# Layer-0 expert weight build: load signalling for its last chunks, and the interleaving of its adds with attention and the routing tables

A Trainium2 kernel in raw Bass, reviewed for correctness before it was run.

## The reference

~~~python
import numpy as np
import jax
import jax.numpy as jnp
def _softmax(x, axis=-1):
    return jax.nn.softmax(x, axis=axis)
def _gelu(x):
    return jax.nn.gelu(x, approximate=True)
def _silu(x):
    return jax.nn.silu(x)
def _sigmoid(x):
    return jax.nn.sigmoid(x)
def _layernorm(x, axis=-1, eps=1e-05):
    m = jnp.mean(x, axis=axis, keepdims=True)
    v = jnp.var(x, axis=axis, keepdims=True)
    return (x - m) / jnp.sqrt(v + eps)
def _scatter_add(tgt, idx, src, axis=0):
    return tgt.at[idx].add(src)
def _segment_sum(src, seg, n):
    return jax.ops.segment_sum(src, seg, n)
kernel_name = 'mk_adaln_ffn_d2_seqx_r4_59dd1c'
def setup_inputs(seed: int=0):
    np.random.seed(seed)
    _w = jnp.asarray
    def _rec_inputs():
        import jax
        import jax.numpy as jnp
        _rk = jax.random.key(seed)
        x = -0.003407 + 1.001 * jax.random.normal(jax.random.fold_in(_rk, 1), (8, 256, 512), jnp.float32)
        _lenS = 256 - jax.random.randint(jax.random.fold_in(_rk, 7), (8,), 0, max(1, 256 // 4) + 1, jnp.int32)
        _lenS2 = 256 - jax.random.randint(jax.random.fold_in(_rk, 8), (8,), 0, max(1, 256 // 4) + 1, jnp.int32)
        itok_Bx257_0_4111 = jax.random.randint(jax.random.fold_in(_rk, 11), (8, 257), 0, 1028, jnp.int32)
        itok_B_37_3939 = jax.random.randint(jax.random.fold_in(_rk, 12), (8,), 37, 985, jnp.int32)
        itok_B_0_6 = jax.random.randint(jax.random.fold_in(_rk, 13), (8,), 0, 7, jnp.int32)
        return (x, itok_Bx257_0_4111, itok_B_37_3939, itok_B_0_6)
    x, itok_Bx257_0_4111, itok_B_37_3939, itok_B_0_6 = _rec_inputs()
    def _L0_cond_setup():
        import jax, jax.numpy as jnp
        import numpy as np
        H, G, HD = (8, 4, 64)
        GSZ = H // G
        BLOCK = 16
        WINDOW = 256
        SCALE = 256.0 ** (-0.5)
        EPS = 1e-06
        THETA = 10000.0
        B, T, D = (16, 4, 512)
        NBLK = 257
        def _rms(x, scale):
            var = jnp.mean(x * x, axis=-1, keepdims=True)
            return x * jax.lax.rsqrt(var + EPS) * (1.0 + scale)
        def _rope(x, pos):
            half = HD // 2
            inv = 1.0 / THETA ** (jnp.arange(half, dtype=jnp.float32) / half)
            ang = pos[:, :, None].astype(jnp.float32) * inv
            cos = jnp.cos(ang)[:, None, :, :]
            sin = jnp.sin(ang)[:, None, :, :]
            x1, x2 = (x[..., :half], x[..., half:])
            return jnp.concatenate([x1 * cos - x2 * sin, x2 * cos + x1 * sin], axis=-1)
        key = jax.random.key(seed)
        ks = jax.random.split(key, 10)
        inv_d = 1.0 / np.sqrt(D)
        return {'x': jax.random.normal(ks[0], (B, T, D), jnp.float32), 'Wq': jax.random.normal(ks[1], (H * HD, D), jnp.float32) * inv_d, 'Wk': jax.random.normal(ks[2], (G * HD, D), jnp.float32) * inv_d, 'Wv': jax.random.normal(ks[3], (G * HD, D), jnp.float32) * inv_d, 'Wo': jax.random.normal(ks[4], (D, H * HD), jnp.float32) * inv_d, 'q_norm_scale': jax.random.normal(ks[5], (HD,), jnp.float32) * 0.02, 'k_norm_scale': jax.random.normal(ks[6], (HD,), jnp.float32) * 0.02, 'k_blocks': jax.random.normal(ks[7], (B * NBLK, G, BLOCK, HD), jnp.float32), 'v_blocks': jax.random.normal(ks[8], (B * NBLK, G, BLOCK, HD), jnp.float32), 'block_tables': jnp.arange(B * NBLK, dtype=jnp.int32).reshape(B, NBLK), 'kv_lens': jax.random.randint(ks[9], (B,), 0, 1024, dtype=jnp.int32)}
    _L0_cond_all = _L0_cond_setup()
    _L0_cond_in = {k: v for k, v in _L0_cond_all.items() if k in ('Wq', 'Wk', 'Wv', 'Wo', 'q_norm_scale', 'k_norm_scale', 'k_blocks', 'v_blocks')}
    del _L0_cond_all
    def _L0_ffn_setup():
        import jax, jax.numpy as jnp
        import numpy as np
        TOP_K = 2
        key = jax.random.key(seed)
        ks = jax.random.split(key, 7)
        B, S, H = (2, 512, 512)
        E, A, NS = (8, 64, 4096)
        x = jax.random.normal(ks[0], (B, S, H), jnp.float32)
        gate_w = jax.random.normal(ks[1], (E, H), jnp.float32) * 0.01
        W = jax.random.normal(ks[2], (H, H), jnp.float32) * 0.02
        atoms = jax.random.normal(ks[3], (A, NS), jnp.float32) * 0.02
        expert_atom_weights = jax.random.normal(ks[4], (E, A), jnp.float32) * 0.1
        importance = jax.random.normal(ks[5], (E, NS), jnp.float32) * 0.1
        mask_idx = jax.random.randint(ks[6], (NS,), 0, H * H, jnp.int32)
        return dict(x=x, gate_w=gate_w, W=W, atoms=atoms, expert_atom_weights=expert_atom_weights, importance=importance, mask_idx=mask_idx)
    _L0_ffn_all = _L0_ffn_setup()
    _L0_ffn_in = {k: v for k, v in _L0_ffn_all.items() if k in ('gate_w', 'W', 'atoms', 'expert_atom_weights', 'importance', 'mask_idx')}
    del _L0_ffn_all
    def _L1_cond_setup():
        import jax, jax.numpy as jnp
        import numpy as np
        B, T, D_IN, D_OUT = (16, 512, 512, 512)
        N_ADAPTERS, RANK = (8, 16)
        key = jax.random.key(seed)
        k_x, k_w, k_a, k_b, k_s, k_idx = jax.random.split(key, 6)
        x = jax.random.normal(k_x, (B, T, D_IN), dtype=jnp.float32)
        W = jax.random.normal(k_w, (D_OUT, D_IN), dtype=jnp.float32) * (1.0 / np.sqrt(D_IN))
        A = jax.random.normal(k_a, (N_ADAPTERS, RANK, D_IN), dtype=jnp.float32) * 0.02
        Bm = jax.random.normal(k_b, (N_ADAPTERS, D_OUT, RANK), dtype=jnp.float32) * 0.02
        scalings = jnp.ones((N_ADAPTERS,), dtype=jnp.float32)
        adapter_idx = jax.random.randint(k_idx, (B,), 0, N_ADAPTERS, dtype=jnp.int32)
        return {'x': x, 'W': W, 'A': A, 'Bm': Bm, 'scalings': scalings, 'adapter_idx': adapter_idx}
    _L1_cond_all = _L1_cond_setup()
    _L1_cond_in = {k: v for k, v in _L1_cond_all.items() if k in ('W', 'A', 'Bm', 'scalings')}
    del _L1_cond_all
    def _L1_ffn_setup():
        import jax, jax.numpy as jnp
        import numpy as np
        NUM_EXPERTS = 8
        HIDDEN = 512
        INTER = 512
        TOP_K = 2
        key = jax.random.key(seed)
        ks = jax.random.split(key, 7)
        hidden_states = jax.random.normal(ks[0], (4, 512, HIDDEN), dtype=jnp.float32)
        gate_w = jax.random.normal(ks[1], (HIDDEN, NUM_EXPERTS), dtype=jnp.float32) * 0.02
        fc1_w = jax.random.normal(ks[2], (NUM_EXPERTS, HIDDEN, INTER), dtype=jnp.float32) * 0.02
        fc1_b = jnp.zeros((NUM_EXPERTS, INTER), dtype=jnp.float32)
        fc2_w = jax.random.normal(ks[3], (NUM_EXPERTS, INTER, HIDDEN), dtype=jnp.float32) * 0.02
        fc2_b = jnp.zeros((NUM_EXPERTS, HIDDEN), dtype=jnp.float32)
        alpha = jax.random.normal(ks[4], (NUM_EXPERTS,), dtype=jnp.float32)
        return {'hidden_states': hidden_states, 'gate_w': gate_w, 'fc1_w': fc1_w, 'fc1_b': fc1_b, 'fc2_w': fc2_w, 'fc2_b': fc2_b, 'alpha': alpha}
    _L1_ffn_all = _L1_ffn_setup()
    _L1_ffn_in = {k: v for k, v in _L1_ffn_all.items() if k in ('gate_w', 'fc1_w', 'fc1_b', 'fc2_w', 'fc2_b', 'alpha')}
    del _L1_ffn_all
    return {'x': x, 'itok_Bx257_0_4111': itok_Bx257_0_4111, 'itok_B_37_3939': itok_B_37_3939, 'itok_B_0_6': itok_B_0_6, 'L0_cond_Wq': _L0_cond_in['Wq'], 'L0_cond_Wk': _L0_cond_in['Wk'], 'L0_cond_Wv': _L0_cond_in['Wv'], 'L0_cond_Wo': _L0_cond_in['Wo'], 'L0_cond_q_norm_scale': _L0_cond_in['q_norm_scale'], 'L0_cond_k_norm_scale': _L0_cond_in['k_norm_scale'], 'L0_cond_k_blocks': _L0_cond_in['k_blocks'], 'L0_cond_v_blocks': _L0_cond_in['v_blocks'], 'L0_ffn_gate_w': _L0_ffn_in['gate_w'], 'L0_ffn_W': _L0_ffn_in['W'], 'L0_ffn_atoms': _L0_ffn_in['atoms'], 'L0_ffn_expert_atom_weights': _L0_ffn_in['expert_atom_weights'], 'L0_ffn_importance': _L0_ffn_in['importance'], 'L0_ffn_mask_idx': _L0_ffn_in['mask_idx'], 'L1_cond_W': _L1_cond_in['W'], 'L1_cond_A': _L1_cond_in['A'], 'L1_cond_Bm': _L1_cond_in['Bm'], 'L1_cond_scalings': _L1_cond_in['scalings'], 'L1_ffn_gate_w': _L1_ffn_in['gate_w'], 'L1_ffn_fc1_w': _L1_ffn_in['fc1_w'], 'L1_ffn_fc1_b': _L1_ffn_in['fc1_b'], 'L1_ffn_fc2_w': _L1_ffn_in['fc2_w'], 'L1_ffn_fc2_b': _L1_ffn_in['fc2_b'], 'L1_ffn_alpha': _L1_ffn_in['alpha']}
def reference(x, itok_Bx257_0_4111, itok_B_37_3939, itok_B_0_6, L0_cond_Wq, L0_cond_Wk, L0_cond_Wv, L0_cond_Wo, L0_cond_q_norm_scale, L0_cond_k_norm_scale, L0_cond_k_blocks, L0_cond_v_blocks, L0_ffn_gate_w, L0_ffn_W, L0_ffn_atoms, L0_ffn_expert_atom_weights, L0_ffn_importance, L0_ffn_mask_idx, L1_cond_W, L1_cond_A, L1_cond_Bm, L1_cond_scalings, L1_ffn_gate_w, L1_ffn_fc1_w, L1_ffn_fc1_b, L1_ffn_fc2_w, L1_ffn_fc2_b, L1_ffn_alpha):
    import jax
    import jax.numpy as jnp
    def _L0_cond_ref(x, Wq, Wk, Wv, Wo, q_norm_scale, k_norm_scale, k_blocks, v_blocks, block_tables, kv_lens):
        import jax, jax.numpy as jnp
        import numpy as np
        H, G, HD = (8, 4, 64)
        GSZ = H // G
        BLOCK = 16
        WINDOW = 256
        SCALE = 256.0 ** (-0.5)
        EPS = 1e-06
        THETA = 10000.0
        B, T, D = (16, 4, 512)
        NBLK = 257
        def _rms(x, scale):
            var = jnp.mean(x * x, axis=-1, keepdims=True)
            return x * jax.lax.rsqrt(var + EPS) * (1.0 + scale)
        def _rope(x, pos):
            half = HD // 2
            inv = 1.0 / THETA ** (jnp.arange(half, dtype=jnp.float32) / half)
            ang = pos[:, :, None].astype(jnp.float32) * inv
            cos = jnp.cos(ang)[:, None, :, :]
            sin = jnp.sin(ang)[:, None, :, :]
            x1, x2 = (x[..., :half], x[..., half:])
            return jnp.concatenate([x1 * cos - x2 * sin, x2 * cos + x1 * sin], axis=-1)
        Bx, Tx, _ = x.shape
        q = jnp.einsum('btd,od->bto', x, Wq).reshape(Bx, Tx, H, HD).transpose(0, 2, 1, 3)
        k = jnp.einsum('btd,od->bto', x, Wk).reshape(Bx, Tx, G, HD).transpose(0, 2, 1, 3)
        v = jnp.einsum('btd,od->bto', x, Wv).reshape(Bx, Tx, G, HD).transpose(0, 2, 1, 3)
        q = _rms(q, q_norm_scale)
        k = _rms(k, k_norm_scale)
        pos = kv_lens[:, None] + jnp.arange(Tx, dtype=jnp.int32)
        q = _rope(q, pos)
        k = _rope(k, pos)
        slot = pos // BLOCK
        off = pos % BLOCK
        blk = jnp.take_along_axis(block_tables, slot, axis=1)
        k_blocks = k_blocks.at[blk, :, off, :].set(k.transpose(0, 2, 1, 3))
        v_blocks = v_blocks.at[blk, :, off, :].set(v.transpose(0, 2, 1, 3))
        k_all = k_blocks[block_tables].transpose(0, 2, 1, 3, 4).reshape(Bx, G, -1, HD)
        v_all = v_blocks[block_tables].transpose(0, 2, 1, 3, 4).reshape(Bx, G, -1, HD)
        S = k_all.shape[2]
        qg = q.reshape(Bx, G, GSZ, Tx, HD)
        scores = jnp.einsum('bghtd,bgsd->bghts', qg, k_all) * SCALE
        kpos = jnp.arange(S, dtype=jnp.int32)
        allowed = (kpos[None, None, :] <= pos[:, :, None]) & (kpos[None, None, :] > pos[:, :, None] - WINDOW)
        scores = jnp.where(allowed[:, None, None, :, :], scores, -jnp.inf)
        p = jax.nn.softmax(scores, axis=-1)
        o = jnp.einsum('bghts,bgsd->bghtd', p, v_all).reshape(Bx, H, Tx, HD)
        o = o.transpose(0, 2, 1, 3).reshape(Bx, Tx, H * HD)
        return jnp.einsum('bto,do->btd', o, Wo)
    def _L0_ffn_ref(x, gate_w, W, atoms, expert_atom_weights, importance, mask_idx):
        import jax, jax.numpy as jnp
        import numpy as np
        TOP_K = 2
        B, S, H = x.shape
        xt = x.reshape(-1, H)
        logits = jnp.clip(xt @ gate_w.T, -50.0, 50.0)
        top_w, top_idx = jax.lax.top_k(logits, TOP_K)
        rw = jax.nn.softmax(top_w, axis=-1)
        deltas = jax.nn.softmax(expert_atom_weights, axis=-1) @ atoms
        weighted = deltas * jax.nn.sigmoid(importance)
        rows = mask_idx // H
        cols = mask_idx % H
        vals = jnp.einsum('tk,tks->ts', rw, weighted[top_idx])
        xg = xt[:, cols]
        contrib = jax.ops.segment_sum((xg * vals).T, rows, num_segments=H)
        out = xt @ W.T + contrib.T
        return out.reshape(B, S, H)
    def _L1_cond_ref(x, W, A, Bm, scalings, adapter_idx):
        import jax, jax.numpy as jnp
        import numpy as np
        B, T, D_IN, D_OUT = (16, 512, 512, 512)
        N_ADAPTERS, RANK = (8, 16)
        H = jnp.einsum('btd,od->bto', x, W)
        A_b = A[adapter_idx]
        B_b = Bm[adapter_idx]
        s_b = scalings[adapter_idx]
        xa = jnp.einsum('btd,brd->btr', x, A_b)
        delta = jnp.einsum('btr,bor->bto', xa, B_b)
        delta = jax.lax.stop_gradient(delta * s_b[:, None, None])
        return H + delta
    def _L1_ffn_ref(hidden_states, gate_w, fc1_w, fc1_b, fc2_w, fc2_b, alpha):
        import jax, jax.numpy as jnp
        import numpy as np
        NUM_EXPERTS = 8
        HIDDEN = 512
        INTER = 512
        TOP_K = 2
        B, S, H = hidden_states.shape
        x = hidden_states.reshape(-1, H)
        probs = jax.nn.softmax(x @ gate_w, axis=-1)
        gate_score, gate_idx = jax.lax.top_k(probs, TOP_K)
        gate_score = gate_score / jnp.sum(gate_score, axis=-1, keepdims=True)
        onehot = jax.nn.one_hot(gate_idx, NUM_EXPERTS, dtype=x.dtype)
        combine = jnp.einsum('tk,tke->te', gate_score, onehot) * alpha[None, :]
        h = jnp.einsum('th,ehi->eti', x, fc1_w) + fc1_b[:, None, :]
        h = jax.nn.gelu(h, approximate=False)
        y = jnp.einsum('eti,eih->eth', h, fc2_w) + fc2_b[:, None, :]
        out = jnp.einsum('eth,te->th', y, combine)
        return out.reshape(B, S, H)
    x = x + _L0_ffn_ref(_L0_cond_ref(x, L0_cond_Wq, L0_cond_Wk, L0_cond_Wv, L0_cond_Wo, L0_cond_q_norm_scale, L0_cond_k_norm_scale, L0_cond_k_blocks, L0_cond_v_blocks, itok_Bx257_0_4111, itok_B_37_3939), L0_ffn_gate_w, L0_ffn_W, L0_ffn_atoms, L0_ffn_expert_atom_weights, L0_ffn_importance, L0_ffn_mask_idx)
    x = x + _L1_ffn_ref(_L1_cond_ref(x, L1_cond_W, L1_cond_A, L1_cond_Bm, L1_cond_scalings, itok_B_0_6), L1_ffn_gate_w, L1_ffn_fc1_w, L1_ffn_fc1_b, L1_ffn_fc2_w, L1_ffn_fc2_b, L1_ffn_alpha)
    return x
_drawn_inputs = setup_inputs
def setup_inputs(seed=0):
    import zlib
    import numpy as np
    out = dict(_drawn_inputs(seed))
    spreads = {'L1_cond_scalings': (1.0, 0.6), 'L1_ffn_fc1_b': (0.0, 0.408), 'L1_ffn_fc2_b': (0.0, 0.1)}
    factors = {'L0_cond_Wq': 3.057,
     'L0_cond_Wk': 19.862,
     'L0_cond_q_norm_scale': 8.0,
     'L0_cond_k_norm_scale': 64.0,
     'L0_cond_k_blocks': 4.105,
     'L0_ffn_gate_w': 37.903,
     'L0_ffn_atoms': 25.087,
     'L0_ffn_expert_atom_weights': 37.31,
     'L0_ffn_importance': 56.304,
     'L1_cond_A': 3.047,
     'L1_cond_Bm': 3.445,
     'L0_cond_Wv': 3.22}
    for name, (base, spread) in spreads.items():
        noise = np.random.default_rng([zlib.crc32(name.encode()), seed]).standard_normal(out[name].shape)
        drawn = base * np.exp(spread * noise) if base else spread * noise
        out[name] = jnp.asarray(drawn.astype(out[name].dtype))
    for name, factor in factors.items():
        out[name] = (out[name] * factor).astype(out[name].dtype)
    return out
~~~

## The kernel before

This version passed the check below.

Parts that the change does not touch are left out, as marked.

~~~python
import itertools
import numpy as np
import concourse.bass as bass
from concourse import mybir
from contextlib import ExitStack
F32 = mybir.dt.float32
BF16 = mybir.dt.bfloat16
I32 = mybir.dt.int32
ALU = mybir.AluOpType
ACT = mybir.ActivationFunctionType
AX = mybir.AxisListType.X
P = 128
NB, T, D = 8, 256, 512
N = NB * T
NT = N // P
KC = D // P
NH, NG, HD = 8, 4, 64
BLK, NBLK = 16, 257
NPHYS = 16 * NBLK
SEQ = BLK * NBLK
WIN = 256
NJ = 2 * WIN
NC = NJ // P
KW = WIN + P
SB = NJ // BLK + 1
SW = T // BLK + 1
SCALE = 256.0 ** -0.5
RMS_EPS = 1e-6
THETA = 10000.0
NE = 8
NS = 4096
ST = NS // P
NTILE = (2 * N + NE * (P - 1)) // P
PAIRS = (NTILE + 1) // 2
FULL = 24
EARLY, SEEN = 8, 4
FP, REST = FULL // 2, NTILE - FULL
BOTH, LAST = (0, 1), tuple(range(NTILE - 2 * (PAIRS - 1)))
REGION = N + P
ROWS = NE * REGION + NE * P
CELLS = D * D
MW = 3
DX = D + 4
DG = D + NE
RANK = 16
BIG = 1e30
KD = NG * HD
HEADS = (0, 2, 1, 3, 4, 6, 5, 7)
# ... lines 49 to 58 left out
def program(nc, d):
    ctx = ExitStack()
    with ctx:
        def sb(name, shape, dt=F32):
            return ctx.enter_context(nc.sbuf_tensor(name, shape, dt))
        def sem(name):
            return ctx.enter_context(nc.semaphore(name))
# ... lines 66 to 119 left out
        stage = [words(R2, 10752 + 1024 * s, [1024]) for s in range(2)]
        tail = [words(R2, 1024 * n, [1024]) for n in range(5)]
        w_o = words(R4, 0, [KC, DG])
        w0_t = words(R4, KC * DG, [KC, D])
# ... lines 124 to 249 left out
        ps = ctx.enter_context(nc.psum_tensor("ps", [P, 8, 512], F32))
        rows_d = nc.dram_tensor("rows", [ROWS, DX], F32, kind="Internal").ap()
# ... lines 252 to 260 left out
        S = {}
        for name in ("rope_d gain_d p0_dma table_d imp_d mask_d atoms_d w_kv w_q raw_dma consts zero_ok rope_in rope_r idx_ok idx_n eaw_in imp_s eaw_ok mark_in mark_ok "
                     "delta wgt_ok eqa cell_ok pre_w pre_c b1_p zdone r_end zrows mscat bk bc e_in e_lg e_row "
                     "s_dot s_mx s_exp s_sc s_pt s_pe s_pv s_ot m_done att_w kv_mm kv_sq kv_nr rst step p1r p1o o_p1 qt_ps qt_sb kt_ps kt_sb q_ss q_nw q_rp xq "
                     "r_sel r_slot r_ok q_ok l_f l_ex l_mt k_mt r_l r_lexp acc_z m_tail xs_sc x2_e x2_sc r_early w5 w1_ok b1_d fc1_d fc2_d c_rt c_rtc").split():
            S[name] = sem(name)
        S2 = {}
        for name in ("mstage kvd kvc "
                     "l_tx l_xt l_mm l_ye l_st k_in k_tx k_xt k_w k_m1 k_hg k_m2 k_ye k_yb k_st k_b2 "
                     "c_in c_x1 c_tx c_xt c_xa c_xe c_h c_x2 c_g c_st").split():
            S2[name] = sem2(name)
        S4 = {name: [sem(f"{name}_{i}") for i in range(4)] for name in ("x_in", "p1k", "l_in")}
        def wait(eng, semaphore, value):
            if not isinstance(value, int) or value > 0:
                eng.wait_ge(semaphore, value)
        USES = {"open": ("p0",),
# ... lines 277 to 280 left out
        NO, NF, NM, NL = (len(USES[k]) for k in ("open", "first", "mid", "last"))
        def uses(B):
            kind = "open" if B < 0 else "first" if B == 0 else "mid" if B < NB - 1 else "last" if B < NB else "after"
            base = 0 if B < 0 else NO if B == 0 else NO + NF + NM * (min(B, NB - 1) - 1) + (NL if B == NB else 0)
            return {x: base + n for n, x in enumerate(USES[kind])}
        def periods(eng, period):
# ... lines 287 to 295 left out
        def _(sp):
# ... lines 297 to 335 left out
                if t == 1:
                    sp.dma_start(raw_wo, d["wo"].rearrange(chunked, p=P)).then_inc(S["raw_dma"], 16)
                if t == 2:
                    sp.dma_start(raw_w1, d["w1"].rearrange(chunked, p=P)).then_inc(S["raw_dma"], 16)
                if t == 3:
                    sp.dma_start(raw_b, d["b_o"].rearrange(chunked, p=P)).then_inc(S["raw_dma"], 16)
                if t in (4, 5):
                    x = t - 4
                    sp.dma_start(atoms[64 * x:64 * x + 64, :], d["atoms"][:, NS // 2 * x:NS // 2 * (x + 1)]).then_inc(S["atoms_d"], 16)
                if t == 6:
                    sp.dma_start(mask_bc, d["mask_idx"].partition_broadcast(P)).then_inc(S["mask_d"], 16)
                if t in (8, 10):
                    zero_cells(t // 2 - 4)
            a0, x0, a1 = (d[n].rearrange("(c p a) n -> c p (a n)", c=NB, p=P) for n in ("acc0", "x", "acc1"))
            mst = d["m_buf"][0:CELLS, :].rearrange("(k p r) e -> p k (r e)", k=KC, p=P)
            def fetch_m(m):
                sp.dma_start(stage[m % 2], mst[:, KC - 1 - m // 4, 1024 * (m % 4):1024 * (m % 4 + 1)]).then_inc(S2["mstage"][m % 2], 16)
            sp.wait_ge(S["o_p1"], 1)
            load_q(1)
            sp.wait_ge(S["s_dot"], 1)
            sp.wait_ge(S["pre_w"], 1)
            for k in range(KC):
                for x in range(2):
                    row = HD * (4 * (k // 2) + 2 * x + k % 2)
                    sp.dma_start(w_o[HD * x:HD * (x + 1), k, 0:D], d["wo_t"][row:row + HD, :]).then_inc(S["att_w"], 16)
            sp.dma_start(w0_t, d["w0_t"].rearrange(chunked, p=P)).then_inc(S["att_w"], 16)
            for n in range(2, 8):
                zero_cells(n)
            sp.dma_start(d["m_buf"][CELLS:CELLS + P, :], zero[:, 0:NE]).then_inc(S["zdone"], 16)
            fetch_of = {4: (0, 1), 5: (2, 3), 6: (4, 5, 6), 7: (7, 8, 9, 10)}
            for b in range(NB):
                if b == 4:
                    sp.wait_ge(S["mscat"], 16 * ST)
                for m in fetch_of.get(b, ())[0:1 if b == 5 else 9]:
                    wait(sp, S["m_done"], m - 1)
                    fetch_m(m)
                if b + 2 < NB:
                    sp.wait_ge(S["bk"], uses(b)["p1"] + 1)
                    load_q(b + 2)
                for m in fetch_of.get(b, ())[1:] if b == 5 else ():
                    sp.wait_ge(S["m_done"], m - 1)
                    fetch_m(m)
                sp.wait_ge(S["s_pv"], 4 * b + 2)
                for c in (b, b + 1) if b == 6 else (b,) if b < 6 else ():
                    sp.dma_start(a0[c], x0[c]).then_inc(S["acc_z"], 16)
                    sp.dma_start(a1[c], zero[:, 0:T // P * D]).then_inc(S["acc_z"], 16)
                if b in (1, 2):
                    e = 4 * (b - 1)
                    sp.dma_start(xs_end[:, e:e + 4, :], zero[:, 0:DX].unsqueeze(1).broadcast_to([P, 4, DX])).then_inc(S["zdone"], 16)
            sp.wait_ge(S["s_dot"], 16 * NB)
            for m in range(11, 16):
                sp.dma_start(tail[m - 11], mst[:, KC - 1 - m // 4, 1024 * (m % 4):1024 * (m % 4 + 1)]).then_inc(S["m_tail"], 16)
            def rows_of(t, slots=BOTH):
                return [sp.value_load(row_i[0:1, bass.ds(t + s, 1)], min_val=0, max_val=ROWS - P) for s in slots]
            def fetch(row, b, load):
                sp.dma_start(xs_in[b], rows_d[bass.ds(row, P), :]).then_inc(load, 16)
            def rows0(i, b, slots=BOTH):
                rows = rows_of(2 * i + 4, slots)
                sp.wait_ge(S["l_mt"], i + 1)
                for s in slots:
                    sp.wait_ge(S2["l_tx"][s], i + 1)
                    fetch(rows[s], b + s, S4["l_in"][b + s])
            def fetch1(rows, slots=BOTH):
                for s in slots:
                    sp.dma_start(rows_in[s], rows_d[bass.ds(rows[s], P), :]).then_inc(S2["k_in"][s], 16)
            def rows1(i, slots=BOTH):
                rows = rows_of(2 * i + 2, slots)
                sp.wait_ge(S["k_mt"], i + 1)
                for s in slots:
                    sp.wait_ge(S2["k_tx"][s], i + 1)
                fetch1(rows, slots)
            b2_v = d["b2"].rearrange("(e n) -> e n", n=D)
            def biases(i, slots=BOTH):
                for s in slots:
                    e = sp.value_load(ex_i[0:1, bass.ds(2 * i + s, 1)], min_val=0, max_val=NE - 1)
                    wait(sp, S2["k_yb"][s], i)
                    sp.dma_start(b2_row[s], b2_v[bass.ds(e, 1), :].broadcast_to([P, D])).then_inc(S2["k_b2"][s], 16)
            sp.wait_ge(S["r_ok"], 1)
            for t in (0, 2):
                rows = rows_of(t)
                sp.wait_ge(S["xs_sc"], 32 * NT)
                for s in BOTH:
                    fetch(rows[s], t + s, S4["l_in"][t + s])
            zero_ends(sp, 1, range(NE // 2))
            with sp.Fori(0, FP // 2 - 1) as h:
                rows0(2 * h, 0)
                rows0(2 * h + 1, 2)
            sp.wait_ge(S["q_ok"], 1)
            sp.wait_ge(S["zrows"], 16 * NE)
            with sp.Fori(FP // 2 - 1, PAIRS // 2 - 2) as h:
                rows0(2 * h, 0)
                rows0(2 * h + 1, 2)
            rows0(PAIRS - 4, 0)
            rows0(PAIRS - 3, 2, LAST)
            acc_v = [d[f"acc{x}"].rearrange("(t p) n -> p t n", p=P) for x in range(2)]
            out_v = d["out"].rearrange("(t p) n -> p t n", p=P)
            def load_sums(t, s):
                sp.dma_start(x_row[s], acc_v[0][:, t, :]).then_inc(S2["c_in"][s], 16)
                sp.dma_start(y1[s], acc_v[1][:, t, :]).then_inc(S2["c_in"][s], 16)
            for s in range(2):
                sp.wait_ge(S2["l_st"][s], 16 * ((NTILE + 1 - s) // 2))
            for s in range(2):
                load_sums(s, s)
# ... lines 439 to 472 left out
        def _(po):
# ... lines 474 to 501 left out
            def step(ins):
                n = next(root_steps)
                ins.then_inc(S["step"], 1)
                po.wait_ge(S["step"], n)
# ... lines 506 to 528 left out
            def new_rows(b):
                po.wait_ge(S["idx_n"], 1 if b < 2 else 2 if b < 5 else 3)
                for c in (2, 3):
                    col = c * NB + b
# ... lines 533 to 603 left out
            def accumulate(sums, rows, made, stored):
                for t in range(NTILE):
                    s = t % 2
                    if t and sums[0] is sums[1]:
                        po.wait_ge(stored[1 - s], 16 * ((t + 1) // 2))
                    elif t > 1:
# ... lines 610 to 618 left out
            for b in range(NB):
# ... lines 620 to 622 left out
                for t in (2 * b, 2 * b + 1):
                    for c in range(2):
                        send(x2_rows, t, c, S["x2_e" if b < SEEN else "x2_sc"])
            for s in range(2):
                po.wait_ge(S2["c_st"][s], 16 * (NT // 2))
# ... lines 628 to 631 left out
        def _(pe):
            def chunks(out, lhs, rhs, first=True, last=True):
                for k in range(KC):
                    m = pe.matmul(out, lhs(k), rhs(k), start=(k == 0 and first), stop=(k == KC - 1 and last))
                return m
            def turn4(out, src):
# ... lines 638 to 694 left out
            def half(x, b):
                lo, hi = (0, D // 2) if x[0] == "a" else (D // 2, DG)
                return chunks(ps[:, b, 0:hi - lo], lambda k: o_t[int(x[1]) % 2][:, k, :], lambda k: w_o[:, k, lo:hi])
            def project(at, x, outs):
# ... lines 699 to 727 left out
            def period(B, s, mid, first, last):
# ... lines 729 to 754 left out
                if first:
                    cell_sums(at, 0)
                else:
                    project(at, "a1", 2 * B)
                turn_pair(B, 2)
# ... lines 760 to 765 left out
                if first:
                    cell_sums(at, 1)
                else:
                    project(at, "h1", 2 * B)
                turn_pair(B, 5)
# ... lines 771 to 863 left out
            def linear(i, first, more):
                for s in range(2):
                    pe.wait_ge(S2["c_xt"][s], i + 1)
                    wait(pe, S2["c_xe"][s], i)
                    if s == 1 and not first:
                        wait(pe, S["c_rtc"], i - 1)
                    chunks(ps[:, 2 + s, 0:P], lambda k: lora_a[:, k, :], lambda k: x1_t[s][:, k, :]).then_inc(S2["c_xa"][s], 1)
                for s in range(2):
                    wait(pe, S2["c_x2"][s], i)
                    chunks(ps[:, 4 + s, 0:D // 2], lambda k: x1_t[s][:, k, :], lambda k: w1_t[:, k, 0:D // 2], last=False)
                    if s == 1 and not first:
                        pe.wait_ge(S2["c_xe"][1], i + 1)
                        count1(i, 3, P)
# ... lines 877 to 892 left out
            def layer1(i, now, after):
                es = [pe.value_load(ex_i[0:1, bass.ds(2 * i + s, 1)], min_val=0, max_val=NE - 1) for s in now]
                begins = isinstance(i, int) and i == 0
                for s in now:
                    if begins and s == 1:
                        pe.wait_ge(S2["c_x2"][1], NT // 2)
                        count1(NT // 2, 5, D // 2)
# ... lines 900 to 930 left out
        def _(ac):
# ... lines 932 to 967 left out
            def copy_bank(b, dst):
                return ac.activation(dst, ps[:, b, :] if len(dst.shape) == 2 else ps[:, b, :].rearrange("p (a b) -> p a b", b=P),
                                     ACT.Copy)
            def squares_of(t, b):
# ... lines 972 to 1005 left out
            def period(B, s, mid, first, last):
# ... lines 1007 to 1020 left out
                if not first:
                    o_out(B - 1, 1, uses(B - 1)["h1"] + 1 if B > 1 else 0)
                expo(B, 4)
                expo(B, 5)
# ... lines 1025 to 1039 left out
                evac_pair(B, 5)
                o_out(B, 0, at["h0"] + 1 if not first else 0)
                expo(B, 13)
                if not last:
# ... lines 1044 to 1117 left out
            def outs(i, more=True):
                for s in range(2):
                    x2_out(i, s)
                    if more:
                        turned(i + 1, s)
                    if s == 0 and (not isinstance(i, int) or i > 0):
                        soft(i - 1)
                ac.drain()
# ... lines 1126 to 1172 left out
        def _(ve):
            TT, TS, CP = ve.tensor_tensor, ve.tensor_scalar, ve.tensor_copy
# ... lines 1175 to 1353 left out
            def rope_q(t, part=(0, 1)):
                if 0 in part:
                    ve.wait_ge(S["q_ss"], t + 1)
                    last = rope(ps[:, 2 if t == 1 else 0, :], rq_a, rq_b, tabq_a, tabq_b, NH, t)
                    if t != 1:
                        last.then_inc(S["bc"], 1)
# ... lines 1360 to 1372 left out
            index = index_work()
            next(index)
            for n in range(NT // 2):
                for x in range(2):
                    rope_k(2 * n + x)
                if n in (0, 1, 2, 3, 4):
                    next(index)
                if n in (2, 4):
                    next(index)
                if n == 5:
                    tables(0, tabq_a, tabq_b)
# ... lines 1384 to 1406 left out
                ve.drain()
                TT(ms_f[:], ms_f[:], dup[:], ALU.mult)
                ve.drain()
                TT(cell_f[:], cell_f[:], ms_f[:], ALU.add)
                ve.drain()
                CP(cell_i[:], cell_f[:])
                ve.drain().then_inc(S["cell_ok"], 1)
            bk, bc = S["bk"], S["bc"]
            def outside(B):
                TS(beyond, jrow[:], neg_len[:, bass.ds(B, 1)], None, ALU.is_lt)
                ve.drain()
                ve.scalar_tensor_tensor(beyond, jrow[:], room[:, bass.ds(B, 1)], beyond, ALU.is_ge, ALU.max)
                ve.drain()
            def build_mask(qt):
                ve.drain()
                ve.scalar_tensor_tensor(mask[:, qt, :], beyond[:, qt * P:qt * P + KW], -BIG, band[:], ALU.mult, ALU.min)
                ve.drain()
            def tops(B, *heads):
                for u in heads:
                    if u == 0:
                        ve.wait_ge(S["q_nw"], B + 1)
                        ve.memset(junk_a[:, 0:1], 0.0)
                    wait(ve, S["s_dot"], 16 * B + u + 1)
                    ve.memset(junk[:, u:u + 1], 0.0)
                    if 16 * B + u - 3 > 0:
                        wait(ve, S["s_exp"], 16 * B + u - 3)
                        ve.memset(junk[:, 16 + u:17 + u], 0.0)
                    ve.tensor_tensor_reduce(out=msk_s[u % 4], in0=ps[:, 2 + u % 4, 0:KW], in1=mask[:, u // NH, :],
                                            scale=q_scale[:, B % 2, u:u + 1], scalar=3e38, op0=ALU.add, op1=ALU.min,
                                            accum_out=nmx[:, u:u + 1]).then_inc(S["s_mx"], 1)
            def scale(B, j):
                v = 2 * j
                wait(ve, S["s_exp"], 16 * B + v + 2)
                ve.reciprocal(rsum[:, v % NH:v % NH + 2], sums[:, v:v + 2])
                ve.drain()
                for u in (v, v + 1):
                    TS(prob[u % 4], prob[u % 4], rsum[:, u % NH:u % NH + 1], None, ALU.mult).then_inc(S["s_sc"], 1)
            def row_high(at, x, t, half):
                wait(ve, bk, at[x] + 1)
                CP(a_rows[:, t, D // 2:D], ps[:, 0, 0:D // 2])
                TS(lg[:, half, :], ps[:, 0, D // 2:DG - D // 2], 50.0, -50.0, ALU.min, ALU.max).then_inc(bc, 1)
            def stage_of(m):
                return stage[m % 2] if m < 11 else tail[m - 11]
            def add_cells():
                for m in range(16):
                    k, r = KC - 1 - m // 4, P * (m % 4)
                    for q in range(2):
                        if q == 0:
                            if m == 12:
                                ve.wait_ge(S["acc_z"], 32 * NB)
                                ve.drain()
                            if m < 11:
                                ve.wait_ge(S2["mstage"][m % 2], 16 * (m // 2 + 1))
                            else:
                                ve.wait_ge(S["m_tail"], 16 * 5)
                        e = slice(4 * q, 4 * q + 4)
                        add = TT(m_w[:, k, e, r:r + P], stage_of(m).rearrange("p (r e) -> p e r", e=NE)[:, e],
                                 w0_t[:, k, r:r + P].unsqueeze(1).broadcast_to([P, 4, P]), ALU.add)
                        if q == 1:
                            add.then_inc(S["m_done"], 1)
                        yield
            def b3(a):
                return a.unsqueeze(2).broadcast_to([P, 2, NE])
            def rb(a):
                return a.unsqueeze(1).broadcast_to([P, 2, NE])
            def choose(layer):
                ve.drain()
                src = lg
                for c in range(2):
                    oh = chosen_e[:, c]
                    red(best2[:, c, :], src[:])
                    ve.drain()
                    if c == 1:
                        gap = TT(diff[:], best2[:, 1, :], best2[:, 0, :], ALU.subtract)
                        if layer == 1:
                            gap.then_inc(S["r_l"], 1)
                    for t in range(2):
                        ve.scalar_tensor_tensor(t1[:, t, :], src[:, t, :], best2[:, c, t:t + 1], rev[:], ALU.is_equal, ALU.mult)
                    ve.drain()
                    red(rr[:, c, :], t1[:])
                    ve.drain()
                    TT(oh, rb(rev[:]), b3(rr[:, c, :]), ALU.is_equal)
                    ve.drain()
                    if c == 0:
                        yield
                        ve.scalar_tensor_tensor(t2[:].rearrange(flat), oh.rearrange(flat), -BIG, lg[:].rearrange(flat),
                                                ALU.mult, ALU.add)
                        ve.drain()
                        src = t2
                TT(selb16[:], chosen_e[:, 0], chosen_e[:, 1], ALU.add).then_inc(S["r_sel"], 1)
                yield
                if layer == 1:
                    TT(t3.rearrange("p c t e -> p (c t) e"), chosen_e[:].rearrange("p c t e -> p (c t) e"),
                       alpha_bc[:].unsqueeze(1).broadcast_to([P, 4, NE]), ALU.mult)
                    ve.drain()
                    red(al[:].rearrange("p c t -> p (c t)"), t3.rearrange("p c t e -> p (c t) e"), ALU.add)
                    ve.drain()
            def place(rows, t, layer, pre, tot_b, done):
                ve.drain()
                TT(t1[:], pre.rearrange("p (t e) -> p t e", e=NE), rb(run[:]), ALU.add)
                CP(t2[:], tot_b.rearrange("p (t e) -> p t e", e=NE)).then_inc(*done)
                ve.drain()
                TT(t1[:, 1, :], t1[:, 1, :], t2[:, 0, :], ALU.add)
                TT(run[:], run[:], t2[:, 0, :], ALU.add)
                if layer == 1:
                    TS(rs2[:], ew[:, 0, :], 1.0, None, ALU.add)
# ... lines 1513 to 1526 left out
                if layer == 0:
                    CP(rows[:, bass.ds(t, 2), D + 1], diff[:])
                else:
                    TT(rows[:, bass.ds(t, 2), D + 1:D + 3].rearrange("p t c -> p c t"), best2[:], al[:], ALU.mult)
                ve.drain().then_inc(S["r_slot"], 1)
# ... lines 1532 to 1553 left out
            def early():
# ... lines 1555 to 1577 left out
                yield
            def tiles(layer):
                lo = EARLY * layer
                ex, exf = ex_c[:, 0:FULL - lo], ex_f[:, 0:FULL - lo]
                ve.drain()
                step(TT(n_row, run[:], base if layer else region0[:], ALU.subtract))
                full_tiles(n_full, n_row)
                u = ends_of(n_full, ntf[0], ntf[1])
                if layer:
                    TS(seg_end[:, 0:NE], u[:], float(lo), None, ALU.add)
                    step(ve.scalar_tensor_tensor(ntf[3][:], n_full, -float(P), span, ALU.mult, ALU.add))
                else:
                    CP(seg_end[:, 0:NE], u[:])
                    step(TS(ntf[3][:], n_full, -float(P), float(REGION), ALU.mult, ALU.add))
# ... lines 1592 to 1594 left out
                step(red(exf, ex[:, :, 0:NE - 1], ALU.add))
                CP(ex_i[:, lo:FULL], exf)
                TS(ex_r[:, lo:FULL], exf, -1.0, float(NE), ALU.mult, ALU.add)
                step(TT(ex, ex, ntf[3][:].unsqueeze(1).broadcast_to(shape), ALU.mult))
                step(red(exf, ex, ALU.add))
                step(ve.scalar_tensor_tensor(exf, iof[:, lo:FULL], float(P), exf, ALU.mult, ALU.add))
                if layer:
                    TS(row_i[:, lo:FULL], exf, base[:, 0:1], -float(P * lo), ALU.add, ALU.add)
                else:
                    CP(row_i[:, lo:FULL], exf)
                ve.drain().then_inc(S["r_ok"], 1)
                yield
                step(ve.scalar_tensor_tensor(n_row, n_full, -float(P), n_row, ALU.mult, ALU.add))
                step(TS(n_part, n_row, 0.0, None, ALU.is_gt))
                u = ends_of(n_part, ntf[0], ntf[1])
                TS(seg_end[:, NE:2 * NE], u[:], seg_end[:, NE - 1:NE], None, ALU.add)
                step(ve.scalar_tensor_tensor(n_gap, n_part, -float(P), ntf[3][:], ALU.mult, ALU.add))
                CP(seg_gap[:, 0:NE - 1], ntf[3][:, 0:NE - 1])
                step(ve.scalar_tensor_tensor(seg_gap[:, NE - 1:NE], n_full[:, 0:1], float(P), ntf[3][:, NE - 1:NE],
                                             ALU.mult, ALU.add))
                if layer:
                    TS(seg_gap[:, NE - 1:NE], seg_gap[:, NE - 1:NE], base[:, 0:1], -float(NE * REGION), ALU.add, ALU.add)
                else:
                    TS(seg_gap[:, NE - 1:NE], seg_gap[:, NE - 1:NE], -float(NE * REGION), None, ALU.add)
                ve.scalar_tensor_tensor(seg_gap[:, NE:2 * NE - 1], n_full[:, 1:NE], float(P), n_gap[:, 0:NE - 1],
                                        ALU.mult, ALU.add)
                CP(seg_gap[:, 2 * NE - 1:2 * NE], n_gap[:, NE - 1:NE])
                step(ve.memset(seg_e, 1.0))
                ve.memset(seg_e[:, NE - 1:NE], 1.0 - NE)
                step(ve.memset(seg_e[:, 2 * NE - 1:2 * NE], 0.0))
                c, w = rest_c[layer], rest_m[layer]
                shape = [P, REST, 2 * NE]
                step(TT(c, seg_end.unsqueeze(1).broadcast_to(shape), tile_io[:].unsqueeze(2).broadcast_to(shape), ALU.is_le))
                step(TT(w, c, seg_e.unsqueeze(1).broadcast_to(shape), ALU.mult))
                step(red(ex_f[:, 0:REST], w, ALU.add))
                CP(ex_i[:, FULL:], ex_f[:, 0:REST])
                TS(ex_r[:, FULL:NTILE], ex_f[:, 0:REST], -1.0, float(NE), ALU.mult, ALU.add)
                step(TT(w, c, seg_gap.unsqueeze(1).broadcast_to(shape), ALU.mult))
                step(red(ex_f[:, 0:REST], w, ALU.add))
                step(ve.scalar_tensor_tensor(ex_f[:, 0:REST], tile_io[:], float(P), ex_f[:, 0:REST], ALU.mult, ALU.add))
                if layer:
                    TS(row_i[:, FULL:], ex_f[:, 0:REST], base[:, 0:1], -float(P * lo), ALU.add, ALU.add)
                else:
                    CP(row_i[:, FULL:], ex_f[:, 0:REST])
                ve.drain().then_inc(S["q_ok"], 1)
                CP(run[:], region0[:])
                yield
            adds = add_cells()
            def between(B, n):
                if B == 0 and n < 4 or B in (1, 2) and n in (1, 3):
                    next(index)
                if B in (5, 6):
                    next(adds, None)
                if B == 7:
                    next(adds, None)
                    next(adds, None)
            def period(B, s, mid, first, last):
                at = uses(B)
                between(B, 0)
                tops(B, 0)
                build_mask(1)
                tops(B, 1)
                between(B, 1)
                tops(B, 2, 3)
                if not first:
                    row_high(at, "h0", 2 * B - 2, 0)
                tops(B, 4)
                if not last:
                    outside(B + 1)
                scale(B, 0)
                tops(B, 5)
                scale(B, 1)
                tops(B, 6, 7)
                between(B, 2)
                if not last:
                    rope_q(2 * B + 2, (0,))
                    build_mask(0)
                tops(B, 8)
                scale(B, 2)
                if not last:
                    rope_q(2 * B + 2, (1,))
                tops(B, 9)
                between(B, 3)
                if first:
                    take_cells(0)
                tops(B, 10, 11)
                scale(B, 3)
                scale(B, 4)
                tops(B, 12, 13)
                between(B, 4)
                if not last:
                    rope_q(2 * B + 3, (0,))
                tops(B, 14, 15)
                scale(B, 5)
                if not last:
                    rope_q(2 * B + 3, (1,))
                if first:
                    take_cells(1)
                    move_cells()
                else:
                    row_high(at, "h1", 2 * B - 1, 1)
                if B in (1, 2):
                    mark(a_rows, 0 if B == 1 else 4, 4 if B == 1 else NT)
                if B == 2:
                    ve.memset(ex_r, 0.0)
                if not first:
                    for _ in choose(0):
                        pass
                scale(B, 6)
                if not first:
                    for _ in place0(at, 2 * B - 2):
                        pass
                scale(B, 7)
                if last:
                    wait(ve, bk, at["a2"] + 1)
                    CP(a_rows[:, 2 * B, 0:D // 2], ps[:, 0, 0:D // 2]).then_inc(bc, 1)
            def mark(rows, r0, r1):
                TS(rows[:, r0:r1, D], iof[:, r0:r1], float(P), 1.0, ALU.mult, ALU.add)
                ve.drain()
                TS(rows[:, r0:r1, D], rows[:, r0:r1, D], part[:, 0:1], None, ALU.add)
                ve.memset(rows[:, r0:r1, D + 2], 0.0)
                ve.drain()
            ve.wait_ge(S["consts"], 2)
            TS(region0[:], iof[:, 0:NE], float(REGION), None, ALU.mult)
            TS(band[:], band[:], -BIG, None, ALU.mult)
            ve.drain()
            CP(run[:], region0[:])
            for s in range(4):
                ve.wait_ge(S4["p1k"][s], 16 * (NT // 4))
                ve.memset(junk[:, 6 + s:7 + s], 0.0)
            rope_q(0)
            rope_q(1)
            outside(0)
            build_mask(0)
            sparse_eq(4, 8)
            cell_weights()
            periods(ve, period)
            at = uses(NB)
            for _ in range(2):
                next(adds, None)
            row_high(at, "h2", NT - 2, 0)
            for _ in range(3):
                next(adds, None)
            ve.wait_ge(S["e_in"], 1)
            TS(lg[:, 1, :], ps[:, 2, D // 2:DG - D // 2], 50.0, -50.0, ALU.min, ALU.max).then_inc(S["e_lg"], 1)
            for _ in choose(0):
                pass
            for _ in place0(at, NT - 2):
                pass
            ends()
            for _ in tiles(0):
                pass
            for _ in adds:
                pass
            ve.wait_ge(S["xs_sc"], 32 * NT)
            def take_meta(x, load, landed, slots, taken):
                for s in slots:
                    ve.wait_ge(load[s], landed)
                    CP(meta[:, s, :], x[s][:, D:DX])
                ve.drain().then_inc(taken, 1)
            def meta0(h, b, slots):
                take_meta(xs_in[b:b + 2], S4["l_in"][b:b + 2], 16 * h + 16, slots, S["l_mt"])
            def meta1(i, slots):
                take_meta(rows_in, S2["k_in"], 16 * i + 16, slots, S["k_mt"])
            def tokens(i, test):
                TS(tok_f[:], meta[:, :, 0], 0.0, float(4 * N), ALU.is_equal, ALU.mult)
                TT(rank[:], meta[:, :, 3], ex_r[:, bass.ds(2 * i, 2)], test)
                ve.drain()
                ve.scalar_tensor_tensor(tok_f[:], tok_f[:], -1.0, meta[:, :, 0], ALU.add, ALU.add)
            def layer0(h, odd, slots, after):
                i = 2 * h + odd
                tokens(i, ALU.not_equal)
                CP(ew_in[:, :, 0], meta[:, :, 1])
                TT(ew_in[:, :, 1], rank[:], meta[:, :, 1], ALU.mult)
                ve.drain().then_inc(S["l_f"], 1)
                if after:
                    meta0(h + odd, 2 - 2 * odd, after)
                ve.wait_ge(S["l_ex"], i + 1)
                TS(w_row[:], ew[:, :, 0], 1.0, None, ALU.add)
                ve.drain()
                ve.reciprocal(w_row[:], w_row[:])
                ve.drain()
                TT(w_row[:], w_row[:], ew[:, :, 1], ALU.mult)
                ve.drain()
                for s in slots:
                    wait(ve, S2["l_st"][s], 16 * i)
                    CP(tok_i[:, s:s + 1], tok_f[:, s:s + 1])
                    ve.wait_ge(S2["l_mm"][s], i + 1)
                    TS(y_sb[s], ps[:, 2 + s, :], w_row[:, s:s + 1], None, ALU.mult).then_inc(S2["l_ye"][s], 1)
                ve.drain()
            meta0(0, 0, BOTH)
            mark(x2_rows, 0, NT)
            with ve.Fori(0, PAIRS // 2 - 1) as h:
                layer0(h, 0, BOTH, BOTH)
                layer0(h, 1, BOTH, BOTH)
            layer0(PAIRS // 2 - 1, 0, BOTH, LAST)
            layer0(PAIRS // 2 - 1, 1, LAST, ())
            for s in range(2):
                ve.wait_ge(S2["l_st"][s], 16 * ((NTILE + 1 - s) // 2))
            def make_x1(i, s):
                ve.wait_ge(S2["c_in"][s], 32 * i + 32)
                ve.memset(junk[:, 8 + s:9 + s], 0.0)
                if not isinstance(i, int) or i > 0:
                    ve.wait_ge(S2["c_st"][s], 16 * i)
                    ve.memset(junk[:, 10 + s:11 + s], 0.0)
# ... lines 1800 to 1802 left out
            def place1(i):
# ... lines 1804 to 1806 left out
                ve.memset(junk[:, 2:3], 0.0)
                b, lo = (5, D // 2) if isinstance(i, int) and i == NT // 2 - 1 else (3, P)
                return place(x2_rows, 2 * i, 1, ps[:, b, lo:lo + 2 * NE], ps[:, b, lo + 2 * NE:lo + 4 * NE], (S["c_rtc"], 1))
            def routed(i):
# ... lines 1811 to 1815 left out
            def linear(i, first, more, between=()):
# ... lines 1817 to 1822 left out
                if not first:
                    routed(i - 1)
                    next(iter(between), None)
                    for _ in place1(i - 1):
                        pass
# ... lines 1828 to 1869 left out
            ends()
            late = tiles(1)
            ve.wait_ge(S["x2_e"], 64 * SEEN)
            next(late)
            layer1(0, BOTH, BOTH)
            next(late)
            with ve.Fori(1, PAIRS - 2) as i:
                layer1(i, BOTH, BOTH)
            layer1(PAIRS - 2, BOTH, LAST)
            layer1(PAIRS - 1, LAST, ())
def kernel(**inputs):
# ... lines 1881 to 1922 left out
    for name, v in ins.items():
        v = t(v)
        arrays["in_" + name] = v
        d[name] = nc.dram_tensor("in_" + name, v.shape, mybir.dt.from_np(v.dtype), kind="ExternalInput").ap()
    for name, shape in (("new_kv", [N, D]), ("qn", [N, D]), ("m_buf", [CELLS + P, NE]), ("xs", [ROWS, D]),
                        ("meta0", [ROWS, MW]), ("meta1", [ROWS, MW]),
                        ("acc0", [N, D]), ("acc1", [N, D])):
        d[name] = nc.dram_tensor(name, shape, F32, kind="Internal").ap()
    d["out"] = nc.dram_tensor("out_x", [N, D], F32, kind="ExternalOutput").ap()
# ... lines 1932 to 1935 left out
~~~

## The change

The layer-0 expert weights are built in sixteen chunks, each loaded by SP from `m_buf` and added to `w0_t` by the vector engine. The change lets chunks 11 and 12 signal through the two `mstage` semaphores, so their adds need not wait for all five tail loads. It shifts adds out of the start of period 5 into period 6. It also publishes only the first half of the routing table (`r_ok`) before the remaining adds and moves the second half (`q_ok`) behind them; SP can begin fetching rows while those adds run.

~~~diff
--- before.py
+++ after.py
@@ -383,9 +383,10 @@
                     e = 4 * (b - 1)
                     sp.dma_start(xs_end[:, e:e + 4, :], zero[:, 0:DX].unsqueeze(1).broadcast_to([P, 4, DX])).then_inc(S["zdone"], 16)
             sp.wait_ge(S["s_dot"], 16 * NB)
             for m in range(11, 16):
-                sp.dma_start(tail[m - 11], mst[:, KC - 1 - m // 4, 1024 * (m % 4):1024 * (m % 4 + 1)]).then_inc(S["m_tail"], 16)
+                sp.dma_start(tail[m - 11], mst[:, KC - 1 - m // 4, 1024 * (m % 4):1024 * (m % 4 + 1)]).then_inc(
+                    S2["mstage"][m % 2] if m < 13 else S["m_tail"], 16)
             def rows_of(t, slots=BOTH):
                 return [sp.value_load(row_i[0:1, bass.ds(t + s, 1)], min_val=0, max_val=ROWS - P) for s in slots]
             def fetch(row, b, load):
                 sp.dma_start(xs_in[b], rows_d[bass.ds(row, P), :]).then_inc(load, 16)
@@ -1454,12 +1455,12 @@
                         if q == 0:
                             if m == 12:
                                 ve.wait_ge(S["acc_z"], 32 * NB)
                                 ve.drain()
-                            if m < 11:
+                            if m < 13:
                                 ve.wait_ge(S2["mstage"][m % 2], 16 * (m // 2 + 1))
                             else:
-                                ve.wait_ge(S["m_tail"], 16 * 5)
+                                ve.wait_ge(S["m_tail"], 16 * 3)
                         e = slice(4 * q, 4 * q + 4)
                         add = TT(m_w[:, k, e, r:r + P], stage_of(m).rearrange("p (r e) -> p e r", e=NE)[:, e],
                                  w0_t[:, k, r:r + P].unsqueeze(1).broadcast_to([P, 4, P]), ALU.add)
                         if q == 1:
@@ -1642,9 +1643,11 @@
             adds = add_cells()
             def between(B, n):
                 if B == 0 and n < 4 or B in (1, 2) and n in (1, 3):
                     next(index)
-                if B in (5, 6):
+                if B == 5 and n >= 2 or B == 6:
+                    next(adds, None)
+                if B == 6 and n in (2, 4):
                     next(adds, None)
                 if B == 7:
                     next(adds, None)
                     next(adds, None)
@@ -1732,20 +1735,22 @@
             at = uses(NB)
             for _ in range(2):
                 next(adds, None)
             row_high(at, "h2", NT - 2, 0)
-            for _ in range(3):
+            for _ in range(2):
                 next(adds, None)
             ve.wait_ge(S["e_in"], 1)
             TS(lg[:, 1, :], ps[:, 2, D // 2:DG - D // 2], 50.0, -50.0, ALU.min, ALU.max).then_inc(S["e_lg"], 1)
             for _ in choose(0):
                 pass
             for _ in place0(at, NT - 2):
                 pass
             ends()
-            for _ in tiles(0):
+            rest = tiles(0)
+            next(rest)
+            for _ in adds:
                 pass
-            for _ in adds:
+            for _ in rest:
                 pass
             ve.wait_ge(S["xs_sc"], 32 * NT)
             def take_meta(x, load, landed, slots, taken):
                 for s in slots:
~~~

## The check

The check is the build for the chip, then a run in the instruction-level simulator with its race detector on. The run must end, and the outputs must be finite and agree with the reference within bounds. The ways it can end:

A. it passes
B. a data race: two accesses to the same memory (SBUF, PSUM or DRAM) that nothing orders, a PSUM bank conflict among them
C. a semaphore race: a wait that different increments can meet, or an increment or clear that is not ordered with a wait and can change what the wait sees
D. deadlock or hang: instructions wait on each other for ever, whether the build finds the cycle, the simulator stops, or the run times out
E. NaN or inf turns up in an output or on the way
F. wrong values: finite, but they differ from the reference by more than the check allows
G. a read of memory that was never written or still holds another tile's data, or an access out of bounds
H. the build refuses the kernel: no space, an operand or instruction that the hardware rules do not allow, or a check of the builder such as low-precision accumulation
I. the chip stops the program with an error

## The review, before the run

**Counts.** `mstage[1]` receives chunks 1, 3, 5, 7, 9 and 11, which is 96. The wait for m=11 is `16 * (11 // 2 + 1)` = 96. `mstage[0]` receives 0, 2, ..., 12, which is 112, and m=12 waits for 112. `m_tail` receives chunks 13 to 15, which is 48, and the wait is `16 * 3`. All totals agree.

**Who may increment while a wait is open.** This is the riskiest place. Chunks 0 to 10 are guarded: SP waits for `m_done >= m - 1` before `fetch_m(m)`. The previous chunk on that semaphore has then been waited for and consumed before the next load can increment it. The tail loop has no such guard. The gate right before it is `sp.wait_ge(S["s_dot"], 16 * NB)`, which is 128.

Add steps, two per chunk:
- Period 5 gives 3 (n = 2, 3, 4).
- Period 6 gives 7, for a total of 10.
- Period 7 gives 10, for a total of 20, so chunks 0 to 9 are done.
- Step 21, the first after `periods(ve, period)`, holds the wait for m=10: `mstage[0] >= 96`.

`tops(7, 14, 15)` itself waits for `s_dot` 128 and comes earlier in the vector stream than step 21. Reaching 128 therefore cannot depend on the m=10 wait.

SP issues load 10 once `m_done >= 9` (step 18, `between(7, 3)`). It then passes `s_pv` and `s_dot` and issues loads 11 and 12. No SP wait covers completion of load 10. Loads 10 and 12 can both be in flight on `mstage[0]`, whose value is 80 before load 10 lands. The wait for 96 can be met by some of load 10's increments and some of load 12's. The Trainium skill's "DMA: Bandwidth & Descriptors" describes this case: engines finish independently, so two DMAs in flight on one semaphore let a wait pass early. The add could then read `stage[0]` before chunk 10 has landed.

Chunk 9 against 11 looks the same as far as the `s_dot` gate goes. The m=9 wait is step 19, in `between(7, 4)`. Score bank `2 + u % 4` for head 15 is last used by head 11, whose `tops` precedes that point. Nothing in the `s_dot` gate orders the m=9 wait before load 11.

The old version put every tail load on `m_tail` and waited for the full 80, so no later load could contribute. Elsewhere the kernel splits DMA semaphores in places: `x2_e` against `x2_sc`, and four-way `x_in`, `p1k` and `l_in`. The issue queue is the same for both loads, but that does not order completion.

**Buffers.** Loads 11 and 12 write `tail[0]` and `tail[1]`, not the `stage` buffers, so no bytes are overwritten early. The fault is in signalling only.

**Deadlock.** With the new steps, m=3 is fetched at `m_done` 2 (step 4, period 6 n=0) and used at step 7. m=6 is fetched at step 10 and used at step 13. m=10 is fetched at step 18 and used at step 21. Each fetch precedes its use, and `load_q(7)` is issued before SP blocks on m=3. No cycle found.

**Table order.** `next(rest)` runs to the `r_ok` yield. The remaining adds need only `acc_z`, `mstage` and `m_tail`, all issued by SP before it waits for `r_ok`. SP waits for `q_ok` later, and `rest` is run to its end, so `run` is still reset. The overlay of `rest_c[0]` and `rest_m[0]` is not visible; a clash with `m_w` would give wrong values, but seems unlikely.

**Generator.** 20 + 2 + 2 = 24 steps leave eight, chunks 12 to 15. The `acc_z` wait and drain still come before m=12. Shapes, dtypes and arithmetic are unchanged.

**Least trust:** `S2["mstage"][m % 2] if m < 13 else S["m_tail"]`, issued without an `m_done` guard.

Chances: A 20%, B 6%, C 68%, D 2%, E 0.5%, F 2%, G 0.5%, H 1%, I 0%.

Forecast: C.

## The result

The version failed with a semaphore race.

~~~text
SemaphoreRace: DVE (I-10589) waits for semaphore $186 mstage_0 >= 96, which can be met by SP (I-191) (incremented it to 96) and also by SP (I-195) (incremented it to 112): on hardware the wait may pass after either.
~~~

## The repair

A later version passed the same check. Against the failing version:

~~~diff
--- before.py
+++ after.py
@@ -378,18 +378,20 @@
                 sp.wait_ge(S["s_pv"], 4 * b + 2)
                 for c in (b, b + 1) if b == 6 else (b,) if b < 6 else ():
                     sp.dma_start(a0[c], x0[c]).then_inc(S["acc_z"], 16)
                     sp.dma_start(a1[c], zero[:, 0:T // P * D]).then_inc(S["acc_z"], 16)
                 if b in (1, 2):
                     e = 4 * (b - 1)
                     sp.dma_start(xs_end[:, e:e + 4, :], zero[:, 0:DX].unsqueeze(1).broadcast_to([P, 4, DX])).then_inc(S["zdone"], 16)
             sp.wait_ge(S["s_dot"], 16 * NB)
             for m in range(11, 16):
+                if m < 13:
+                    sp.wait_ge(S2["mstage"][m % 2], 16 * (m // 2))
                 sp.dma_start(tail[m - 11], mst[:, KC - 1 - m // 4, 1024 * (m % 4):1024 * (m % 4 + 1)]).then_inc(
                     S2["mstage"][m % 2] if m < 13 else S["m_tail"], 16)
             def rows_of(t, slots=BOTH):
                 return [sp.value_load(row_i[0:1, bass.ds(t + s, 1)], min_val=0, max_val=ROWS - P) for s in slots]
             def fetch(row, b, load):
                 sp.dma_start(xs_in[b], rows_d[bass.ds(row, P), :]).then_inc(load, 16)
             def rows0(i, b, slots=BOTH):
                 rows = rows_of(2 * i + 4, slots)
                 sp.wait_ge(S["l_mt"], i + 1)
~~~

## Why

**The fault.** The change sends the loads of chunks 11 and 12 to semaphores that the staged loads already use: `S2["mstage"][m % 2] if m < 13 else S["m_tail"]`. The tail loop issues the load of chunk 12 with nothing that waits for the previous load on the same semaphore. `fetch_m` for the later staged chunks is preceded by a wait on `m_done`; between `fetch_m(10)` and the tail loop SP waits only for `s_pv` and then at `sp.wait_ge(S["s_dot"], 16 * NB)`.

**The numbers on `mstage_0`.** The even chunks 0, 2, 4, 6, 8 and 10 bring it to 96, and chunk 12 brings it to 112. The two increments in the message, "incremented it to 96" and "incremented it to 112", are therefore the loads of chunks 10 and 12. The waiter at 96 is the add of chunk 10, through `16 * (m // 2 + 1)` with m = 10.

**The order of events.** Chunk m takes two steps of `adds`. The new schedule takes 3 steps in period 5, 7 in period 6 and 10 in period 7, so chunks 0 to 9 are added by the end of period 7. The wait for chunk 10 is step 21, after the periods.

SP issues load 10 once `m_done` is 9, which step 18 gives. SP then waits for `s_pv` and for `s_dot` at 128, and issues loads 11 and 12. `tops` of heads 14 and 15 in period 7 waits for the same `s_dot` count before step 21, so SP can issue load 12 while VectorE has not yet reached its wait.

Neither SP wait concerns the completion of load 10. The semaphore stands at 80 with two loads in flight and 32 increments to come. Any 16 of them satisfy the wait for 96.

**The repair.** Before each of the two loads it adds `sp.wait_ge(S2["mstage"][m % 2], 16 * (m // 2))`. For m = 12 that is 96, so load 12 is issued only when load 10 has landed. For m = 11 it is 80, so load 11 follows load 9.

No increment of load 12 can then occur below 96. The wait of VectorE at 96 cannot pass before chunk 10 is in `stage[0]`, however late VectorE arrives. This cures the fault and does not merely quiet the checker. It cannot deadlock by itself, because each new wait needs only loads that SP has already issued.

**What has nothing to do with it.** The repair leaves the new steps in `between`, the shorter `range(2)` and the split of `tiles(0)` around the adds, and that version passes. The total of 20 steps by the end of period 7 is also the old total (5 + 5 + 10), so the wait for chunk 10 did not move across the end of the periods. The count of 48 on `m_tail` is right.

**What is not settled.** The message names only `mstage_0`. Chunks 9 and 11 share `mstage_1` as chunks 10 and 12 share `mstage_0`, and the repair guards that pair too. No run shows whether that pair was racing as well, or whether lines left out already ordered it.

## On a chip

Yes, it could do harm: VectorE could add part of `stage[0]` before chunk 10 has landed, so some expert weights would be built from stale bytes with no error raised. This rests on the Trainium skill's "DMA: Bandwidth & Descriptors", which reports freshly landed chunks read partly stale on trn2 when two DMAs in flight shared a semaphore. No chip run of this kernel is shown.

## The review in hindsight

The review was right, down to the semaphore, the value and the pair of loads. The deciding step was to ask what SP knows when it issues the tail loads: "No SP wait covers completion of load 10." It had first checked that the final totals of 96, 112 and 48 agree, and did not stop there.

It also showed that the gate does not help by accident. `s_dot` at 128 is awaited in `tops(7, 14, 15)`, which stands before step 21 in the vector stream, so the gate can open before VectorE reaches its wait for 96.

Its remark that chunk 9 against chunk 11 "looks the same" is neither confirmed nor refuted: the tool names only `mstage_0`, while the repair guards both.

## What to carry to other kernels

When a load is moved onto a semaphore that earlier loads already use, matching totals are not enough. For each wait, ask whether a later load can be in flight before the one awaited has fully landed; if so, 16 increments from a mixture of the two can pass it. While the two share a semaphore and the wait names the earlier load's count alone, the issuer must first be ordered after that load's landing, by its own wait for the full count or by a wait for an event ordered after the landing, or have proof that the consumer has passed its wait. A gate on some other event, such as the `s_dot` count here, proves neither unless that event is itself ordered after the landing or after the consumer's wait, and the order in which one engine issues two DMAs does not order their completion.
